# A change to a kernel

A Trainium2 kernel in Tile. Each change is traced through the code before it is run; then its result is given, and at the end why.

## The inputs

From the reference program:

~~~python
kernel_name = 'mk_seq_postln_d4_jaxref_r8_ac17f0'
~~~

The reference program's inputs, by name, type and shape:

~~~text
L0_attn_x: float32 [8, 256, 128]
L0_attn_ig_w: float32 [8, 16, 16]
L0_attn_ig_b: float32 [8, 16]
L0_attn_ag_w: float32 [8, 16, 16]
L0_attn_ag_b: float32 [8, 16]
L0_attn_a_param: float32 [128]
L0_ffn_wqkv: float32 [2, 128, 1536]
L0_ffn_q_scale: float32 [2, 64]
L0_ffn_k_scale: float32 [2, 64]
L0_ffn_wo: float32 [2, 512, 128]
L0_ffn_ln_g: float32 [2, 128]
L0_ffn_ln_b: float32 [2, 128]
L0_ffn_w1: float32 [2, 128, 682]
L0_ffn_b1: float32 [2, 682]
L0_ffn_w2: float32 [2, 341, 128]
L0_ffn_b2: float32 [2, 128]
L1_attn_W_in: float32 [128, 512]
L1_attn_conv_w: float32 [256, 1, 4]
L1_attn_conv_b: float32 [256]
L1_attn_W_xproj: float32 [256, 33]
L1_attn_w_dt: float32 [256]
L1_attn_b_dt: float32 [256]
L1_attn_A_log: float32 [256, 16]
L1_attn_D_param: float32 [256]
L1_attn_W_out: float32 [256, 128]
L1_ffn_w_router: float32 [128, 32]
L1_ffn_w_gate: float32 [32, 128, 128]
L1_ffn_w_up: float32 [32, 128, 128]
L1_ffn_w_down: float32 [32, 128, 128]
L2_attn_la_wqs: float32 [16, 128, 64]
L2_attn_la_wks: float32 [16, 128, 64]
L2_attn_la_wvs: float32 [16, 128, 64]
L2_attn_la_pw: float32 [1024, 128]
L2_attn_la_pb: float32 [128]
L2_attn_la_g: float32 [128]
L2_attn_la_b: float32 [128]
L2_attn_lf_w1: float32 [128, 512]
L2_attn_lf_b1: float32 [512]
L2_attn_lf_w2: float32 [512, 128]
L2_attn_lf_b2: float32 [128]
L2_attn_lf_g: float32 [128]
L2_attn_lf_b: float32 [128]
L2_attn_sa_wqs: float32 [16, 128, 64]
L2_attn_sa_wks: float32 [16, 128, 64]
L2_attn_sa_wvs: float32 [16, 128, 64]
L2_attn_sa_pw: float32 [1024, 128]
L2_attn_sa_pb: float32 [128]
L2_attn_sa_g: float32 [128]
L2_attn_sa_b: float32 [128]
L2_attn_pf_w1: float32 [128, 512]
L2_attn_pf_b1: float32 [512]
L2_attn_pf_w2: float32 [512, 128]
L2_attn_pf_b2: float32 [128]
L2_attn_pf_g: float32 [128]
L2_attn_pf_b: float32 [128]
L2_ffn_router_w: float32 [8, 128]
L2_ffn_rg: float32 [8, 128, 512]
L2_ffn_ru: float32 [8, 128, 512]
L2_ffn_rd: float32 [8, 512, 128]
L2_ffn_sg: float32 [128, 1024]
L2_ffn_su: float32 [128, 1024]
L2_ffn_sd: float32 [1024, 128]
L3_attn_w_qkv: float32 [128, 384]
L3_attn_w_o: float32 [128, 128]
L3_attn_log_xi: float32 [16]
L3_ffn_weight: float32 [128, 128]
L3_ffn_alpha: float32 [1]
L3_ffn_bias: float32 [128]
~~~

## The kernel

This version passes the check below. Parts that the changes do not touch are left out, as marked.

~~~python
from contextlib import ExitStack, contextmanager
import numpy as np
import concourse.bass as bass
import concourse.tile as tile
from concourse import mybir
from concourse.masks import make_identity
from concourse._compat import with_exitstack
F32 = mybir.dt.float32
BF = mybir.dt.bfloat16
I32 = mybir.dt.int32
AF = mybir.ActivationFunctionType
ALU = mybir.AluOpType
AX = mybir.AxisListType
PSUM = bass.MemoryType.PSUM
DRAM = bass.MemoryType.DRAM
P = 128
B = 8
S = 256
T = B * S
NT = T // P
EPS = 1e-5
NEG = -1.0e30
_V = {}
def _vcols():
    n = 0
    def add(name, k=1):
        nonlocal n
        _V[name] = n
        n += k
# ... lines 30 to 50 left out
    add("lxi", 16)
    add("alpha")
    add("bias")
    _V["n"] = n
_vcols()
_C = {}
_M = {}
def _tables():
    f = np.float32
    cols, n = [], 0
    def add(name, a):
        nonlocal n
        a = np.asarray(a, f)
        _C[name] = (n, n + a.shape[1])
        n += a.shape[1]
        cols.append(a)
# ... lines 67 to 73 left out
    sc = np.power(base[None, :], power[:, None]).astype(f)
    sc = np.concatenate([sc, sc], -1)
    cos, sin = np.cos(fr), np.sin(fr)
    sgn = np.concatenate([-np.ones(32, f), np.ones(32, f)])[None, :]
    tiles = lambda a: a.reshape(2, P, 64).transpose(1, 0, 2).reshape(P, P)
    add("rot", np.concatenate([tiles(a) for a in (cos * sc * f(2048.0), sin * sc * sgn * f(2048.0), cos / sc * f(256.0), sin / sc * sgn * f(256.0))], 1))
    inv3 = np.power(f(10000.0), -(np.arange(0, 8, 2, dtype=f) / f(8)))
    th = t[:, None] * inv3[None, :]
    c3, s3 = np.cos(th), np.sin(th)
    cc, ss = np.ones((P, S), f), np.zeros((P, S), f)
    for h in range(16):
        if (h % 4) >> 1 & 1:
            for m in range(4):
                for odd in range(2):
                    cc[8 * h + 2 * m + odd] = c3[:, m]
                    ss[8 * h + 2 * m + odd] = s3[:, m] if odd else -s3[:, m]
    add("c3", cc)
    add("s3", ss)
    i = np.arange(P)[:, None]
    add("dist", np.concatenate([abs(i - np.arange(P)[None]), abs(i + P - np.arange(S)[None])], 1))
    r = np.zeros((P, 4), f)
# ... lines 95 to 97 left out
    add("iota32", np.tile(np.arange(32, dtype=f) - 32, (P, 1)))
    add("iota8", np.tile(np.arange(8, dtype=f) - 8, (P, 1)))
# ... lines 100 to 103 left out
    mcols, m = [], 0
    def madd(name, a):
        nonlocal m
        a = np.asarray(a, f)
        _M[name] = (m, m + a.shape[1])
        m += a.shape[1]
        mcols.append(a)
    def mask(bad):
        return np.where(bad, f(NEG), f(0))
    k0, k1 = np.arange(P)[None], np.arange(S)[None]
    w = i % 64
    madd("band", np.concatenate([mask((i < k0) | (i > k0 + 64)), mask((k0 < w) | (k0 > w + 64))], 1))
    madd("causal", np.concatenate([mask(i < k0), mask(i + P < k1)], 1))
    madd("blk8", mask((i % 32) // 8 != k0[:, :32] // 8))
    madd("upto", (i <= k0).astype(f))
    _M["n"] = m
    return np.concatenate(cols, 1), np.concatenate(mcols, 1)
_TABLES = _tables()
def _layout(d):
# ... lines 123 to 126 left out
    vec = np.zeros((P, _V["n"]), f)
    def put(name, a):
        a = np.asarray(a).reshape(-1)
        k = (a.size + P - 1) // P
        for j in range(k):
            part = a[j * P : (j + 1) * P]
            vec[: part.size, _V[name] + j] = part
# ... lines 134 to 151 left out
    for m in ("lf", "pf"):
        for n in ("b1", "b2", "g", "b"):
            put(f"{m}_{n}", d[f"L2_attn_{m}_{n}"])
    put("lxi", np.repeat(d["L3_attn_log_xi"], P))
    put("alpha", np.repeat(d["L3_ffn_alpha"], P))
    put("bias", d["L3_ffn_bias"])
    out["vec"] = vec
    out["cst"], out["msk"] = _TABLES
# ... lines 160 to 165 left out
    def chunks(w):
        k = (w.shape[0] + P - 1) // P
        a = np.zeros((k * P, w.shape[1]), f)
        a[: w.shape[0]] = w
        return a.reshape(k, P, -1).transpose(1, 0, 2).reshape(P, -1)
# ... lines 171 to 195 left out
    return {k: np.ascontiguousarray(v) for k, v in out.items()}
def interleave(gens, depth, lag):
    gens, live, t0 = list(gens), [], 0.0
    while gens or live:
        while gens and len(live) < depth:
            live.append([t0, gens.pop(0)])
            t0 += lag
        g = min(live, key=lambda g: g[0])
        try:
            g[0] += next(g[1])
        except StopIteration:
            live.remove(g)
            t0 = g[0]
class _Kernel:
    def __init__(self, ctx, tc, ins, out):
        self.tc, self.nc, self.ins, self.out = tc, tc.nc, ins, out
        nc = self.nc
        pool = lambda name, bufs=1, **kw: ctx.enter_context(tc.tile_pool(name=name, bufs=bufs, **kw))
        self.pool = pool
        self.const = const = pool("const")
        self.xs = pool("xs", 2)
# ... lines 217 to 220 left out
        self.w0 = self.scope.enter_context(tc.tile_pool(name="w0", bufs=1)).tile([P, 2, n], F32, name="w_local")
        self.x = self.xs.tile([P, T], F32, tag="x", name="x_in")
        nc.sync.dma_start(self.x, ins["x"])
        self.wg = const.tile([P, 2, P], F32, name="wg")
        nc.sync.dma_start(self.wg, ins["wg"].rearrange("p (a b) -> p a b", a=2))
        self.vec = const.tile([P, _V["n"]], F32, name="vec")
        nc.sync.dma_start(self.vec, ins["vec"])
        ncst = _C["start"][0]
        self.cst = const.tile([P, ncst], F32, name="cst")
        nc.sync.dma_start(self.cst, ins["cst"][:, :ncst])
        self.msk = const.tile([P, _M["n"]], BF, name="msk")
        nc.gpsimd.dma_start(self.msk, ins["msk"])
        self.ident = const.tile([P, P], F32, name="ident")
        make_identity(nc, self.ident)
        self.identb = const.tile([P, P], BF, name="identb")
        nc.vector.tensor_copy(self.identb, self.ident)
        self.mean = const.tile([P, P], F32, name="mean")
        nc.gpsimd.memset(self.mean, 1.0 / P)
        self.onesb = const.tile([P, P], BF, name="onesb")
# ... lines 240 to 242 left out
        self.w1 = const.tile([P, ins["w1"].shape[1]], F32, name="w1")
        nc.sync.dma_start(self.w1, ins["w1"])
        self.w3 = const.tile([P, ins["w3"].shape[1]], F32, name="w3")
        nc.sync.dma_start(self.w3, ins["w3"])
    def v(self, name, j=0, n=1):
        c = _V[name] + j
        return self.vec[:, c : c + n]
    def c(self, name):
        a, b = _C[name]
        return self.cst[:, a:b]
    def m(self, name):
        a, b = _M[name]
        return self.msk[:, a:b]
    @contextmanager
    def banks(self, **tags):
        with self.tc.tile_pool(name="ps", bufs=1, space=PSUM) as self.ps:
            self.tags = tags
            yield
    def psum(self, tag="M", name="ps"):
        return self.ps.tile([P, 512], F32, tag=tag, name=name, bufs=self.tags[tag])
    def mm(self, out, lhsT, rhs, start=True, stop=True):
        return self.nc.tensor.matmul(out, lhsT, rhs, start=start, stop=stop)
    def exp_ln(self):
        i = self.nc.scalar.preload_act_table_set("natural_log_exp_and_others")
        self.tc.keep_in_program_order(i)
    def layernorm(self, pool, src, dst, g=None, b=None, eps=EPS, tag="ln", view=None):
        nc = self.nc
        n = src.shape[-1]
        mean = self.psum(name="ln_mean")[:, :n]
        self.mm(mean, self.mean, src)
        xc = pool.tile([P, n], F32, tag=tag + "xc", name="ln_xc")
        nc.vector.tensor_sub(xc, src, mean)
        sq = pool.tile([P, n], F32, tag=tag + "sq", name="ln_sq")
        nc.scalar.activation(sq, xc, AF.Square)
        var = self.psum(name="ln_var")[:, :n]
        self.mm(var, self.mean, sq)
        rs = pool.tile([P, n], F32, tag=tag + "rs", name="ln_rs")
        nc.scalar.activation(rs, var, AF.Ln, bias=eps)
        nc.scalar.activation(rs, rs, AF.Exp, scale=-0.5)
        view = view or (lambda a: a)
        if g is None:
            nc.vector.tensor_mul(dst, view(xc), view(rs))
        else:
            nc.vector.tensor_mul(xc, xc, rs)
            nc.vector.tensor_scalar(dst, view(xc), g, b, ALU.mult, ALU.add)
    def softmax(self, small, work, sc, groups, keys, tag):
        nc = self.nc
        nm = small.tile([P, groups], F32, tag="nm", name="nm")
        nc.vector.tensor_reduce(nm, sc, AX.X, ALU.max, negate=True)
        e = work.tile([P, groups, keys], F32, tag=tag, name="e")
        sm = small.tile([P, groups], F32, tag="sm", name="sm")
        for g in range(groups):
            nc.scalar.activation(e[:, g, :], sc[:, g, :], AF.Exp, bias=nm[:, g : g + 1], accum_out=sm[:, g : g + 1])
        rc = small.tile([P, groups], F32, tag="rc", name="rc")
        nc.vector.reciprocal(rc, sm)
        return e, rc
    def transposed(self, work, src, tag="pt"):
        pt = self.psum("B", "pt")
        for j in range(4):
            self.nc.tensor.transpose(pt[:, j * P : (j + 1) * P], src[:, j * P : (j + 1) * P], self.ident)
        sb = work.tile([P, 4, P], F32, tag=tag, name="ptsb")
        self.nc.any.tensor_copy(sb.rearrange("p a b -> p (a b)"), pt)
        return sb
    def rglru(self):
        nc, tc = self.nc, self.tc
        x = self.x
        y = self.xs.tile([P, T], F32, tag="x", name="x_rglru")
        with tc.tile_pool(name="l0", bufs=1) as w, tc.tile_pool(name="l0t", bufs=2) as wk:
            c1 = self.softplus(w, self.v("apar"), 1, "sp")
            nc.vector.tensor_scalar(c1, c1, -8.0, None, ALU.mult)
            c2 = w.tile([P, 1], F32, name="c2")
            nc.vector.tensor_scalar(c2, c1, 2.0, None, ALU.mult)
            start = w.tile([P, T], F32, name="start")
            nc.scalar.dma_start(start, self.ins["cst"][:, _C["start"][0] : _C["start"][1]])
            cont = w.tile([P, T], F32, name="cont")
            nc.gpsimd.memset(cont, 1.0)
            nc.gpsimd.memset(cont.rearrange("p (b s) -> p b s", b=B)[:, :, 0:1], 0.0)
            sh = w.tile([P, B, S], F32, name="sh")
            nc.gpsimd.memset(sh[:, :, 0:1], 0.0)
            gx = w.tile([P, T], F32, name="gx")
            ga = w.tile([P, T], F32, name="ga")
# ... lines 324 to 337 left out
            pp = w.tile([P, T], F32, name="pp")
# ... lines 339 to 350 left out
    def softplus(self, pool, src, n, tag, scale=1.0, bias=0.0):
        nc = self.nc
        e = pool.tile([P, n], F32, tag=tag + "e", name="sp_e")
        nc.scalar.activation(e, src, AF.Abs, scale=scale, bias=bias)
        nc.scalar.activation(e, e, AF.Exp, scale=-1.0)
        l = pool.tile([P, n], F32, tag=tag + "l", name="sp_l")
        nc.scalar.activation(l, e, AF.Ln, bias=1.0)
        t = pool.tile([P, n], F32, tag=tag + "t", name="sp_t")
# ... lines 359 to 361 left out
        nc.scalar.activation(t, src, AF.Relu, scale=scale, bias=bias)
        nc.vector.tensor_add(l, l, t)
        return l
    def shift(self, dst, src):
        nc = self.nc
        nc.gpsimd.tensor_copy(dst[0:64, :], src[0:64, :])
        nc.gpsimd.memset(dst[64:P, 0:1], 0.0)
        nc.vector.tensor_copy(dst[64:P, 1:S], src[64:P, 0 : S - 1])
    def local_qk(self, l, h, w, rot, work, small, pools):
        nc = self.nc
        ss = small.tile([P, 4, 8], F32, tag="ss", name="ss")
        rn = small.tile([P, 4, 8], F32, tag="rn", name="rn")
        ts = []
        for n in range(2):
            for t in range(2):
                ps = self.psum("Q", "qk")
                self.mm(ps, h[:, t * P : (t + 1) * P], w[:, l, 512 * n : 512 * (n + 1)])
                sq = work.tile([P, 8, 64], F32, tag="qsq", name="qsq")
                nc.scalar.activation(sq.rearrange("p a b -> p (a b)"), ps, AF.Square)
                nc.vector.tensor_reduce(ss[:, 2 * n + t, :], sq, AX.X, ALU.add)
                t1 = work.tile([P, 8, 64], F32, tag="t1", name="t1", bufs=3)
                t2 = work.tile([P, 8, 2, 32], F32, tag="t2", name="t2", bufs=3)
# ... lines 384 to 397 left out
            dst = pools.tile([P, 4, S], F32, tag="qk"[n], name="qk"[n])
# ... lines 399 to 419 left out
    def local_attention(self, l, h, w, rot, work, small, pools):
        nc = self.nc
        q, k, rn = yield from self.local_qk(l, h, w, rot, work, small, pools)
        v = pools.tile([P, 3, 512], F32, tag="v", name="v")
# ... lines 424 to 428 left out
        ot = pools.tile([P, 4, S], F32, tag="ot", name="ot")
        parts = (((0, P, 0, 0),), ((128, 64, 64, 1), (192, 64, 128, 2)))
        for t in range(2):
# ... lines 432 to 442 left out
            for j, sc in enumerate(scs):
                rq = rn[:, t, :].rearrange("p (g j) -> p j g", j=2)[:, j, :]
                nm = small.tile([P, 4], F32, tag="nm", name="nm")
                nc.vector.tensor_reduce(nm, sc, AX.X, ALU.max, negate=True)
                nc.vector.tensor_tensor(nm, nm, rq, ALU.mult)
                e = work.tile([P, 4, P], F32, tag="e", name="e", bufs=3)
                sm = small.tile([P, 4], F32, tag="sm", name="sm")
# ... lines 450 to 453 left out
                rc = small.tile([P, 4], F32, tag="rc", name="rc")
# ... lines 455 to 469 left out
    def local_block(self, l, x, w, rot, work, small, pools):
        nc = self.nc
        wo = w[:, l, 1536:2048].rearrange("p (c f) -> p c f", c=4)
        w1 = w[:, l, 2048:2730]
        w2 = w[:, l, 2730:3114].rearrange("p (c f) -> p c f", c=3)
        h = work.tile([P, S], F32, tag="h", name="h", bufs=3)
        self.shift(h, x)
        yield 1.0
        ot = yield from self.local_attention(l, h, w, rot, work, small, pools)
        ps = self.psum("M", "wo")
        for c in range(4):
            self.mm(ps[:, 0:S], wo[:, c, :], ot[:, c, :], c == 0, c == 3)
        x2 = work.tile([P, S], F32, tag="x2", name="x2", bufs=3)
        nc.vector.tensor_add(x2, ps[:, 0:S], x)
        h2 = work.tile([P, S], F32, tag="h2", name="h2")
# ... lines 485 to 488 left out
        ge = work.tile([P, 3, S], F32, tag="ge", name="ge")
        size = lambda c: min(P, 341 - c * P)
        gs = [self.psum("M", "g") for _ in range(2)]
# ... lines 492 to 498 left out
        ps = self.psum("M", "a")
# ... lines 500 to 505 left out
        ps = self.psum("M", "w2")
# ... lines 507 to 509 left out
        x3 = work.tile([P, S], F32, tag="x3", name="x3", bufs=3)
# ... lines 511 to 513 left out
    def local(self):
        nc, tc = self.nc, self.tc
        w = self.w0
        y = self.xs.tile([P, T], F32, tag="x", name="x_local")
        with (
            tc.tile_pool(name="lo1", bufs=1) as one,
            tc.tile_pool(name="lo", bufs=2) as work,
            tc.tile_pool(name="los", bufs=6) as small,
            tc.tile_pool(name="lop", bufs=2) as pools,
        ):
            rot = one.tile([P, 2, 4, 2, 64], F32, name="rot")
            scales = one.tile([P, 2, 4, 64], F32, name="scales")
# ... lines 526 to 530 left out
            def one_sequence(b):
                x = x0 = self.x[:, bass.ts(b, S)]
                for l in range(2):
                    x = yield from self.local_block(l, x, w, rot, work, small, pools)
                s = work.tile([P, S], F32, tag="h2", name="s")
                nc.vector.tensor_add(s, x, x0)
                self.layernorm(work, s, y[:, bass.ts(b, S)])
                yield 5.0
# ... lines 539 to 544 left out
        self.wf = self.fw.tile([P, 2, 1024], F32, name="w_ffn")
        nc.sync.dma_start(self.wf.rearrange("p l f -> p (l f)"), self.ins["wf"])
    def mamba(self):
# ... lines 548 to 551 left out
        y = self.xs.tile([P, T], F32, tag="x", name="x_mamba")
        with (
            tc.tile_pool(name="ma1", bufs=1) as one,
            tc.tile_pool(name="ma", bufs=2) as work,
            tc.tile_pool(name="mas", bufs=3) as scan,
        ):
            na = one.tile([P, 32], F32, name="na")
# ... lines 559 to 561 left out
            for i in range(4):
                d = one.tile([P, 2, S], F32, name=f"da{i}")
# ... lines 564 to 566 left out
            for i in range(4):
                cs = bass.ts(i, 512)
                xb = self.x[:, cs]
                xp = work.tile([P, 2, 2, S + 3], F32, tag="xp", name="xp")
                nc.gpsimd.memset(xp[:, :, :, 0:3], 0.0)
                sz = work.tile([P, 2, 512], F32, tag="sz", name="sz")
                xc = work.tile([P, 2, 512], F32, tag="xc", name="xc")
# ... lines 574 to 589 left out
                xs = work.tile([33, 512], F32, tag="xs", name="xs")
                nc.any.tensor_copy(xs, ps[0:33, :])
                def spread(row, tag):
                    ps = self.psum(tag, "spread")
                    self.mm(ps, self.ident[0:33, row : row + 1].to_broadcast([33, P]), xs)
                    return ps
# ... lines 596 to 598 left out
                u = work.tile([P, 2, 512], F32, tag="u", name="u")
# ... lines 600 to 604 left out
                for n in range(16):
                    bn = spread(1 + n, "A")
                    cn = spread(17 + n, "B")
                    for c in range(2):
# ... lines 609 to 612 left out
                        db = scan.tile([P, 512], F32, tag="db", name="db")
                        nc.vector.tensor_mul(db, u[:, c, :], bn)
                        hs = scan.tile([P, 512], F32, tag="hs", name="hs")
# ... lines 616 to 618 left out
                yg = work.tile([P, 2, 512], F32, tag="yg", name="yg")
# ... lines 620 to 625 left out
                s = work.tile([P, 512], F32, tag="s", name="s")
# ... lines 627 to 629 left out
    def first_best(self, pool, lg, iota, ne, tag):
# ... lines 631 to 633 left out
        mx = pool.tile([P, NT], F32, name=tag + "mx")
        nc.vector.tensor_reduce(mx, lg, AX.X, ALU.max)
        oh = pool.tile(shp, F32, name=tag + "oh")
        nc.vector.tensor_tensor(oh, lg, mx.unsqueeze(2).to_broadcast(shp), ALU.is_equal)
        nc.vector.tensor_tensor(oh, oh, io, ALU.mult)
        ix = pool.tile([P, NT], F32, name=tag + "ix")
# ... lines 640 to 642 left out
    def places(self, pool, sel, ne):
        nc = self.nc
        shp = [P, NT, ne]
        sb = pool.tile(shp, BF, name="selb")
# ... lines 647 to 653 left out
        pre = pool.tile(shp, F32, name="pre")
# ... lines 655 to 659 left out
    def slots(self, pool, pos_all, oh, ix, ne, cap, tag):
        nc = self.nc
        nc_rows = ne * cap
        t = pool.tile([P, NT, ne], F32, name=tag + "t")
        nc.vector.tensor_mul(t, pos_all, oh)
        pos = pool.tile([P, NT], F32, name=tag + "pos")
        nc.vector.tensor_reduce(pos, t, AX.X, ALU.add)
        ok = pool.tile([P, NT], F32, name=tag + "ok")
        nc.vector.tensor_scalar(ok, pos, float(cap), None, ALU.is_le)
        sl = pool.tile([P, NT], F32, name=tag + "sl")
        nc.vector.tensor_scalar(sl, ix, float(cap), float(nc_rows - 1), ALU.mult, ALU.add)
        nc.vector.tensor_add(sl, sl, pos)
        sc = pool.tile([P, NT], F32, name=tag + "sc")
        nc.vector.tensor_scalar(sc, ok, -100000.0, 100000.0, ALU.mult, ALU.add)
        nc.vector.tensor_add(sc, sc, sl)
        put = pool.tile([P, NT], I32, name=tag + "put")
        nc.vector.tensor_copy(put, sc)
        nc.vector.tensor_scalar(sl, sl, float(nc_rows - 1), None, ALU.min)
        get = pool.tile([P, NT], I32, name=tag + "get")
        nc.vector.tensor_copy(get, sl)
        return put, get, ok
    def token_rows(self, pool):
        rows = pool.tile([P, NT, P], F32, name="rows")
        for g in range(4):
            ps = self.psum("B", "rows")
            for j in range(4):
                self.nc.tensor.transpose(ps[:, j * P : (j + 1) * P], self.x[:, bass.ts(4 * g + j, P)], self.ident)
            self.nc.any.tensor_copy(rows[:, 4 * g : 4 * g + 4, :].rearrange("p a b -> p (a b)"), ps)
        return rows
    def dispatch(self, pool, rows, puts, nrows, name):
        nc = self.nc
        nb = nrows // P
        buf = self.dram.tile([nrows, P], F32, name=name)
        zero = pool.tile([P, nb, P], F32, name="zero")
        nc.gpsimd.memset(zero, 0.0)
        nc.sync.dma_start(buf.rearrange("(p a) d -> p a d", p=P), zero)
        for put in puts:
# ... lines 697 to 708 left out
        bt = pool.tile([P, nrows], F32, name="bt")
# ... lines 710 to 715 left out
    def gather(self, pool, buf, get, t, tag):
        r = pool.tile([P, P], F32, tag=tag, name="got")
        self.nc.gpsimd.indirect_dma_start(
            out=r,
            out_offset=None,
            in_=buf,
            in_offset=bass.IndirectOffsetOnAxis(ap=get[:, t : t + 1], axis=0),
        )
        return r
    def moe1(self):
        nc, tc = self.nc, self.tc
        E, CAP = 32, 80
        router = self.w1[:, 834:866]
        x = self.x
        y = self.xs.tile([P, T], F32, tag="x", name="x_moe1")
        def weights(g):
            w = self.wmoe.tile([P, 3, 4, P], F32, tag="w", name="w_moe1")
            for k, n in enumerate(("gate", "up", "down")):
                nc.sync.dma_start(w[:, k], self.ins[f"e1{n}"][4 * g : 4 * g + 4].rearrange("e h f -> h e f"))
            return w
        ws = [weights(g) for g in range(3)]
        with (
            tc.tile_pool(name="m1", bufs=1) as one,
            tc.tile_pool(name="m1w", bufs=3) as work,
            tc.tile_pool(name="raw", bufs=1) as raw,
        ):
            wr = raw.tile([P, 2, 4096], F32, name="w_attn")
# ... lines 743 to 747 left out
            lg = one.tile([P, NT, E], F32, name="lg")
# ... lines 749 to 754 left out
            gate = one.tile([P, NT], F32, name="gate")
# ... lines 756 to 761 left out
            ybuf = self.dram.tile([E * CAP, P], F32, name="ybuf1")
            yv = ybuf.rearrange("(e c) d -> c e d", c=CAP)
            for g in range(E // 4):
# ... lines 765 to 770 left out
                sg = work.tile([P, 4 * CAP], F32, tag="sg", name="sg")
# ... lines 772 to 776 left out
                ys = work.tile([CAP, 4, P], F32, tag="ys", name="ys")
# ... lines 778 to 780 left out
            for i in range(4):
# ... lines 782 to 788 left out
                s = work.tile([P, 512], F32, tag="s", name="s")
# ... lines 790 to 792 left out
    def fold(self, w, name, pool):
        nc = self.nc
        wqt, wkt, wvt, pw = (w[:, 1024 * j : 1024 * (j + 1)].rearrange("p (c f) -> p c f", c=8) for j in range(4))
        kq = pool.tile([P, 16, P], F32, name=name + "_kq")
        vp = pool.tile([P, 4, 4, P], F32, name=name + "_vp")
# ... lines 798 to 810 left out
        ps = self.psum(name="less")
        for c in range(8):
            self.mm(ps[:, :P], wvt[:, c, :], pw[:, c, :], c == 0, c == 7)
        res = pool.tile([P, P], F32, name=name + "_res")
        nc.vector.tensor_sub(res, self.ident, ps[:, :P])
        bias = pool.tile([P, P], F32, name=name + "_bias")
        nc.vector.tensor_scalar(bias, self.ident, self.v(name + "_pb"), None, ALU.mult)
        return kq, vp, res, bias
    def fold_layers(self, w):
        nc = self.nc
        self.ones = self.fw.tile([P, P], F32, name="ones")
        nc.gpsimd.memset(self.ones, 1.0)
        self.fws, self.fbs = [], []
        for l, (a, m) in enumerate((("la", "lf"), ("sa", "pf"))):
            self.fws.append(self.fold(w[:, l, :], a, self.fw))
            fb = self.fw.tile([P, P], F32, name=m + "_bias")
            nc.vector.tensor_scalar(fb, self.ident, self.v(m + "_b2"), None, ALU.mult)
            self.fbs.append(fb)
    def normed(self, ps, work, small, tag):
        nc = self.nc
        st = small.tile([P, 2, 6], F32, tag="st", name="st")
        mv = small.tile([P, 2, 2], F32, tag="mv", name="mv")
# ... lines 833 to 835 left out
        rs = small.tile([P, 2], F32, tag="rs", name="rs")
        nc.scalar.activation(rs, mv[:, :, 1], AF.Ln, bias=EPS)
        nc.scalar.activation(rs, rs, AF.Exp, scale=-0.5)
        z = work.tile([P, 2, P], F32, tag=tag, name="z")
# ... lines 840 to 842 left out
    def by_channel(self, z):
        zt = self.psum("B", "zt")
        for t in range(2):
            self.nc.tensor.transpose(zt[:, t * P : (t + 1) * P], z[:, t, :], self.ident)
        return zt[:, :S]
    def mha(self, x, fw, mask, name, work, small, pools):
        nc = self.nc
        kq, vp, res, bias = fw
        kp = []
        for g in range(4):
            k = pools.tile([P, 4, S], F32, tag="kp", name="kp", bufs=8)
# ... lines 854 to 861 left out
        rows = [slice(32 * c, 32 * c + 32) for c in range(4)]
        es = []
        for t in range(2):
# ... lines 865 to 873 left out
            nm = small.tile([P, 16], F32, tag="nm", name="nm")
            nc.vector.tensor_reduce(nm, sc3, AX.X, ALU.max)
            e = work.tile([P, 16, 32], F32, tag="e", name="e", bufs=4)
            nc.vector.tensor_tensor(e, sc3, nm.unsqueeze(2).to_broadcast([P, 16, 32]), ALU.subtract)
            nc.scalar.activation(e, e, AF.Exp)
            sm = small.tile([P, 16], F32, tag="sm", name="sm")
            nc.vector.tensor_reduce(sm, e, AX.X, ALU.add)
            rc = small.tile([P, 16], F32, tag="rc", name="rc")
# ... lines 882 to 886 left out
        for t in range(2):
            v = pools.tile([P, 4, 4, P], F32, tag="vs", name="vs", bufs=3)
# ... lines 889 to 909 left out
    def ffn(self, x, w, name, bias, work, small):
# ... lines 911 to 913 left out
        h = work.tile([P, 4, S], F32, tag="fh", name="fh")
# ... lines 915 to 932 left out
    def chunked(self):
        nc, tc = self.nc, self.tc
        w = self.wf
        y = self.xs.tile([P, T], F32, tag="x", name="x_chunked")
# ... lines 937 to 940 left out
        with (
            tc.tile_pool(name="ch", bufs=3) as work,
            tc.tile_pool(name="chs", bufs=6) as small,
            tc.tile_pool(name="chp", bufs=2) as pools,
        ):
            def affine(z, name, tag, view=None):
                zt = self.by_channel(z)
                x = work.tile([P, S], F32, tag=tag, name="x_" + name)
                src, dst = view(zt, x) if view else (zt, x)
                nc.vector.tensor_scalar(dst, src, self.v(name + "_g"), self.v(name + "_b"), ALU.mult, ALU.add)
                return x
            def one_sequence(b):
                cs = bass.ts(b, S)
                xb = self.x[:, cs]
                z = yield from self.mha(xb, self.fws[0], None, "la", work, small, pools)
                x1 = affine(z, "la", "x1")
                yield 1.0
                z = yield from self.ffn(x1, w[:, 0, :], "lf", self.fbs[0], work, small)
                x2 = affine(z, "lf", "x2", there)
                yield 1.0
                z = yield from self.mha(x2, self.fws[1], self.m("blk8"), "sa", work, small, pools)
                x3 = affine(z, "sa", "x1")
                yield 1.0
                z = yield from self.ffn(x3, w[:, 1, :], "pf", self.fbs[1], work, small)
                x4 = affine(z, "pf", "x2", back)
                yield 1.0
                out = self.psum("M", "out").rearrange("p (t d) -> p t d", t=4)
                for t in range(2):
                    self.mm(out[:, t, :], x4[:, t * P : (t + 1) * P], self.ident, True, False)
                    self.mm(out[:, t, :], xb[:, t * P : (t + 1) * P], self.ident, False, True)
                z = self.normed(out[:, 0:2, :], work, small, "z")
                yield 3.0
                nc.any.tensor_copy(y[:, cs], self.by_channel(z))
                yield 1.0
            interleave([one_sequence(b) for b in range(B)], 3, 18.0)
        self.x = y
    def moe2(self):
        nc, tc = self.nc, self.tc
        E, CAP = 8, 320
        router = self.w1[:, 866:874]
        x = self.x
        y = self.xs.tile([P, T], F32, tag="x", name="x_moe2")
        def weights(e):
            w = self.wmoe.tile([P, 3, 512], F32, tag="w", name="w_moe2")
            nc.sync.dma_start(w[:, 0, :], self.ins["e2rg"][e])
            nc.sync.dma_start(w[:, 1, :], self.ins["e2ru"][e])
            nc.sync.dma_start(w[:, 2, :].rearrange("p (c h) -> p c h", c=4), self.ins["e2rd"][e].rearrange("(c p) h -> p c h", p=P))
            return w
        ws = [weights(e) for e in range(3)]
        with (
            tc.tile_pool(name="m2", bufs=1) as one,
            tc.tile_pool(name="m2w", bufs=2) as work,
        ):
            wsh = one.tile([P, 3, 1024], F32, name="w_shared")
# ... lines 995 to 997 left out
            lg = one.tile([P, NT, E], F32, name="lg")
            ps = self.psum(name="lg")
            pss = self.psum(name="ssq")
            for t in range(NT):
                sq = work.tile([P, P], F32, tag="xsq", name="xsq")
# ... lines 1003 to 1005 left out
            rs = one.tile([P, NT], F32, name="rs")
# ... lines 1007 to 1012 left out
            sel = one.tile([P, NT, E], F32, name="sel")
# ... lines 1014 to 1026 left out
            ybuf = self.dram.tile([E * CAP, P], F32, name="ybuf2")
            for e in range(E):
                w = ws.pop(0) if ws else weights(e)
                xe = bt[:, e * CAP : (e + 1) * CAP]
                h = work.tile([P, 4, CAP], F32, tag="h", name="h")
# ... lines 1032 to 1037 left out
                ys = work.tile([P, 3, P], F32, tag="ys", name="ys")
# ... lines 1039 to 1048 left out
            for i in range(4):
                cs = bass.ts(i, 512)
                acc = self.psum(name="acc")
                for c in range(8):
# ... lines 1053 to 1055 left out
                    h = work.tile([P, 512], F32, tag="sh", name="sh")
# ... lines 1057 to 1059 left out
                s = one.tile([P, 512], F32, name=f"s{i}")
# ... lines 1061 to 1063 left out
            for i in range(4):
# ... lines 1065 to 1074 left out
                nc.vector.tensor_add(s, s, ps)
                self.layernorm(work, s, y[:, cs])
        self.x = y
    def typed(self):
        nc, tc = self.nc, self.tc
        wq, wk, wv = (self.w3[:, j * P : (j + 1) * P] for j in range(3))
        wqp, wkp = (self.w3[:, 384 + j * P : 384 + (j + 1) * P] for j in range(2))
        wo = self.w3[:, 640:768]
        y = self.xs.tile([P, T], F32, tag="x", name="x_typed")
        with (
            tc.tile_pool(name="ty1", bufs=1) as one,
            tc.tile_pool(name="ty", bufs=2) as work,
            tc.tile_pool(name="tys", bufs=4) as small,
        ):
            nxi = one.tile([P, 16], F32, name="nxi")
            nc.scalar.activation(nxi, self.v("lxi", 0, 16), AF.Exp)
            nc.vector.reciprocal(nxi, nxi)
            nc.vector.tensor_scalar(nxi, nxi, -1.0, None, ALU.mult)
            dg = one.tile([P, 8, P], F32, name="dg")
            for i in range(8):
                nc.vector.tensor_scalar(dg[:, i, :], self.ident, nxi[:, 2 * i + 1 : 2 * i + 2], None, ALU.mult)
            dist, causal, sel = self.c("dist"), self.m("causal"), self.c("sel4")
            for b in range(B):
                cs = bass.ts(b, S)
                xb = self.x[:, cs]
                rot = []
                for wt, wp in ((wq, wqp), (wk, wkp)):
                    ps = self.psum()
                    self.mm(ps[:, 0:S], wt, xb)
                    self.mm(ps[:, S:512], wp, xb)
                    t1 = work.tile([P, S], F32, tag=f"t{len(rot)}", name="t1")
                    nc.vector.tensor_mul(t1, ps[:, 0:S], self.c("c3"))
                    t2 = work.tile([P, S], F32, tag="t2", name="t2")
                    nc.vector.tensor_mul(t2, ps[:, S:512], self.c("s3"))
                    nc.gpsimd.tensor_add(t1, t1, t2)
                    rot.append(t1)
                q, k = rot
                qm = work.tile([P, 4, S], F32, tag="qm", name="qm")
                for r in range(4):
                    nc.vector.tensor_scalar(qm[:, r, :], q, sel[:, r : r + 1], None, ALU.mult)
                v = work.tile([P, 2, P], F32, tag="v", name="v")
                ps = self.psum()
                for t in range(2):
                    self.mm(ps[:, t * P : (t + 1) * P], xb[:, t * P : (t + 1) * P], wv)
                nc.any.tensor_copy(v.rearrange("p a b -> p (a b)"), ps[:, 0:S])
                otr = self.psum(name="otr")
                for t in range(2):
                    keys = P * (t + 1)
                    per = 512 // keys
                    off = slice(0, P) if t == 0 else slice(P, P + S)
                    mask = causal[:, off].unsqueeze(1).to_broadcast([P, per, keys])
                    qs = slice(t * P, (t + 1) * P)
                    o = self.psum(name="o")
                    rcs = small.tile([P, 16], F32, tag="rcs", name="rcs")
                    for h0 in range(0, 16, per):
                        rows = slice(32 * (h0 // 4), 32 * (h0 // 4) + 32)
                        sc = self.psum("A", "sc").rearrange("p (g k) -> p g k", g=per)
                        self.mm(sc, self.identb, mask, True, False)
                        for g in range(per):
                            h = h0 + g
                            if h % 2:
                                self.mm(sc[:, g, :], dg[:, h // 2, :], dist[:, off], False, False)
                            self.mm(sc[:, g, :], qm[rows, h % 4, qs], k[rows, 0:keys], False, g == per - 1)
                        e, rc = self.softmax(small, work, sc, per, keys, "e")
                        nc.vector.tensor_copy(rcs[:, h0 : h0 + per], rc)
                        pt = self.transposed(work, e.rearrange("p g k -> p (g k)"))
                        for g in range(per):
                            h = h0 + g
                            for kt in range(t + 1):
                                self.mm(o[:, 8 * h : 8 * h + 8], pt[:, g * (t + 1) + kt, :], v[:, kt, 8 * h : 8 * h + 8], kt == 0, kt == t)
                    on = work.tile([P, 16, 8], F32, tag="on", name="on")
                    nc.vector.tensor_tensor(on, o[:, 0:P].rearrange("p (h d) -> p h d", h=16), rcs.unsqueeze(2).to_broadcast([P, 16, 8]), ALU.mult)
                    nc.tensor.transpose(otr[:, qs], on.rearrange("p h d -> p (h d)"), self.ident)
                ot = work.tile([P, S], F32, tag="ot", name="ot")
                nc.any.tensor_copy(ot, otr[:, 0:S])
                ps = self.psum()
                self.mm(ps[:, 0:S], wo, ot)
                s = work.tile([P, S], F32, tag="s", name="s")
                nc.vector.tensor_add(s, ps[:, 0:S], xb)
                self.layernorm(work, s, y[:, cs])
        self.x = y
    def ternary(self):
        nc, tc = self.nc, self.tc
        wt = self.w3[:, 768:896]
        with tc.tile_pool(name="te1", bufs=1) as one, tc.tile_pool(name="te", bufs=2) as work:
            ab = one.tile([P, 1], F32, name="ab")
            nc.vector.tensor_reduce(ab, wt, AX.X, ALU.add, apply_absolute_value=True)
            ps = self.psum()
            self.mm(ps[:, 0:1], self.mean, ab)
            th = one.tile([P, 1], F32, name="th")
            nc.vector.tensor_scalar(th, ps[:, 0:1], 1.0 / P, 0.7, ALU.mult, ALU.mult)
            nth = one.tile([P, 1], F32, name="nth")
            nc.vector.tensor_scalar(nth, th, -1.0, None, ALU.mult)
            lo = one.tile([P, P], F32, name="lo")
            nc.vector.tensor_scalar(lo, wt, nth, self.v("alpha"), ALU.is_lt, ALU.mult)
            we = one.tile([P, P], F32, name="we")
            nc.vector.tensor_scalar(we, wt, th, self.v("alpha"), ALU.is_gt, ALU.mult)
            nc.vector.tensor_sub(we, we, lo)
            for i in range(4):
                cs = bass.ts(i, 512)
                ps = self.psum()
                self.mm(ps, we, self.x[:, cs])
                s = work.tile([P, 512], F32, tag="s", name="s")
                nc.vector.scalar_tensor_tensor(s, ps, self.v("bias"), self.x[:, cs], ALU.add, ALU.add)
                z = work.tile([P, 512], F32, tag="z", name="z")
                self.layernorm(work, s, z)
                nc.sync.dma_start(self.out[:, cs], z)
BANKS = {"local": dict(Q=2, T=1, A=2, B=1, M=2), "chunked": dict(K=3, A=2, B=1, M=2)}
STAGES = ("rglru", "local", "mamba", "moe1", "chunked", "moe2", "typed", "ternary")
@with_exitstack
def kernel_body(ctx: ExitStack, tc: tile.TileContext, ins, out, stages=STAGES):
    k = _Kernel(ctx, tc, ins, out)
    for s in stages:
        with k.banks(**BANKS.get(s, dict(A=2, B=2, M=4))):
            getattr(k, s)()
    if stages[-1] != "ternary":
        k.nc.sync.dma_start(out, k.x)
def kernel(**inputs):
    import concourse.bacc as _bacc
    from concourse.bass_utils import run_bass_kernel_spmd as _run
    nc = _bacc.Bacc("TRN2", target_bir_lowering=False, num_devices=1)
    arrays = {f"in_{n}_dram": a for n, a in _layout(inputs).items()}
    ins = {
        n[3:-5]: nc.dram_tensor(n, a.shape, mybir.dt.from_np(a.dtype), kind="ExternalInput").ap() for n, a in arrays.items()
    }
    out = nc.dram_tensor("out_0_dram", (P, T), F32, kind="ExternalOutput").ap()
    with tile.TileContext(nc) as tc:
        kernel_body(tc, ins, out)
    r = _run(nc, [arrays], core_ids=[0])
    return np.ascontiguousarray(np.asarray(r.results[0]["out_0_dram"]).T).reshape(B, S, P)
~~~

## The check

Each version is built for the chip and then run in the instruction-level simulator with its race detector on. The run must end, and the outputs must be finite and agree with the reference within bounds. A version can fail by a data race, a semaphore race, a deadlock, NaN or inf, wrong values, a read of memory that it has not written, or a refusal by the build. The simulator fills memory that was never written with NaN and refuses most reads of bytes that still belong to an earlier tile. Tile gives a tile its slot at its first write; tiles of one tag take their slots in the order in which the code first writes them, while other ready work may be reordered; a deadlock over slots is found when the kernel is built. The race detector takes semaphore waits and drains, with what follows from them, as order. Queue order serves between TensorE's matmuls and transposes, except in the row-tile case below; on another engine it does not order a compute instruction's write after an earlier compute instruction's read, whatever the distance. It also counts as data races, when nothing orders them, two engines on one PSUM bank and 32-partition quadrant, reads included; two matmuls from different row tiles of one tiling mode into one bank and quadrant; and two Pool instructions in which different Q7 cores both read or both write the same 16 partitions, the cores being counted from each operand's start partition. A wait on an engine's compute instruction covers its earlier compute instructions. Most reads of SBUF or PSUM bytes last written under another tensor's name are refused, padding included.

## Change 1, to the kernel above

~~~diff
--- before.py
+++ after.py
@@ -48,7 +48,7 @@
         add(f"{m}_b1", 4)
         for name in ("b2", "g", "b"):
             add(f"{m}_{name}")
-    add("lxi", 16)
+    add("lxi", 2)
     add("alpha")
     add("bias")
     _V["n"] = n
@@ -90,7 +90,7 @@
     add("c3", cc)
     add("s3", ss)
     i = np.arange(P)[:, None]
-    add("dist", np.concatenate([abs(i - np.arange(P)[None]), abs(i + P - np.arange(S)[None])], 1))
+    add("place", np.where(i % 32 == 0, np.arange(S)[None] - P, 0))
     r = np.zeros((P, 4), f)
     for p in range(P):
         r[p, (p // 8) % 4] = 8.0 ** -0.5
@@ -110,10 +110,10 @@
         mcols.append(a)
     def mask(bad):
         return np.where(bad, f(NEG), f(0))
-    k0, k1 = np.arange(P)[None], np.arange(S)[None]
+    k0 = np.arange(P)[None]
     w = i % 64
     madd("band", np.concatenate([mask((i < k0) | (i > k0 + 64)), mask((k0 < w) | (k0 > w + 64))], 1))
-    madd("causal", np.concatenate([mask(i < k0), mask(i + P < k1)], 1))
+    madd("causal", mask(i < k0))
     madd("blk8", mask((i % 32) // 8 != k0[:, :32] // 8))
     madd("upto", (i <= k0).astype(f))
     _M["n"] = m
@@ -152,7 +152,7 @@
     for m in ("lf", "pf"):
         for n in ("b1", "b2", "g", "b"):
             put(f"{m}_{n}", d[f"L2_attn_{m}_{n}"])
-    put("lxi", np.repeat(d["L3_attn_log_xi"], P))
+    vec[::32, _V["lxi"] : _V["lxi"] + 2] = d["L3_attn_log_xi"].reshape(4, 4)[:, 1::2]
     put("alpha", np.repeat(d["L3_ffn_alpha"], P))
     put("bias", d["L3_ffn_bias"])
     out["vec"] = vec
@@ -1075,120 +1075,143 @@
                 nc.vector.tensor_add(s, s, ps)
                 self.layernorm(work, s, y[:, cs])
         self.x = y
+    def ternary_weights(self, pool):
+        nc = self.nc
+        wt = self.w3[:, 768:896]
+        ab = pool.tile([P, 1], F32, name="ab")
+        nc.vector.tensor_reduce(ab, wt, AX.X, ALU.add, apply_absolute_value=True)
+        ps = self.psum()
+        self.mm(ps[:, 0:1], self.mean, ab)
+        th = pool.tile([P, 1], F32, name="th")
+        nc.vector.tensor_scalar(th, ps[:, 0:1], 1.0 / P, 0.7, ALU.mult, ALU.mult)
+        nth = pool.tile([P, 1], F32, name="nth")
+        nc.vector.tensor_scalar(nth, th, -1.0, None, ALU.mult)
+        lo = pool.tile([P, P], F32, name="lo")
+        nc.vector.tensor_scalar(lo, wt, nth, self.v("alpha"), ALU.is_lt, ALU.mult)
+        we = pool.tile([P, P], F32, name="we")
+        nc.vector.tensor_scalar(we, wt, th, self.v("alpha"), ALU.is_gt, ALU.mult)
+        nc.vector.tensor_sub(we, we, lo)
+        return we
+    def typed_attention(self, xb, vm, decay, ones, work, small):
+        nc = self.nc
+        rot = []
+        for n in range(2):
+            ps = self.psum("M", "proj")
+            self.mm(ps[:, 0:S], self.w3[:, n * P : (n + 1) * P], xb)
+            self.mm(ps[:, S:512], self.w3[:, 384 + n * P : 384 + (n + 1) * P], xb)
+            t1 = work.tile([P, S], F32, tag="qk"[n], name="qk"[n])
+            nc.vector.tensor_mul(t1, ps[:, 0:S], self.c("c3"))
+            t2 = work.tile([P, S], F32, tag="t2", name="t2")
+            nc.vector.tensor_mul(t2, ps[:, S:512], self.c("s3"))
+            nc.gpsimd.tensor_add(t1, t1, t2)
+            rot.append(t1)
+            yield 1.5
+        q, k = rot
+        km = work.tile([P, 4, S], F32, tag="km", name="km")
+        nc.gpsimd.tensor_tensor(
+            km, k.unsqueeze(1).to_broadcast([P, 4, S]), self.c("sel4").unsqueeze(2).to_broadcast([P, 4, S]), ALU.mult
+        )
+        ps = self.psum("M", "v")
+        for t in range(2):
+            self.mm(ps[:, t * P : (t + 1) * P], xb[:, t * P : (t + 1) * P], self.w3[:, 256:384])
+            nc.vector.tensor_copy(
+                vm[:, t].rearrange("p (r x) -> p r x", r=4)[:, :, 0:P].rearrange("p r (g e) -> p r g e", g=4)[:, :, :, 0:8],
+                ps[:, t * P : (t + 1) * P].rearrange("p (g r d) -> p r g d", g=4, r=4),
+            )
+        yield 2.0
+        o = self.psum("O", "o")
+        grp = [slice(32 * g, 32 * g + 32) for g in range(4)]
+        units = [(t, rs, gs) for t, rs in ((0, (0, 4)), (1, (0, 2)), (1, (2, 4))) for gs in ((0, 1), (2, 3))]
+        def scores(t, rs, gs):
+            qs, keys = slice(t * P, (t + 1) * P), P * (t + 1)
+            nr = rs[1] - rs[0]
+            scs = [self.psum("A", "sc").rearrange("p (r k) -> p r k", r=nr) for _ in gs]
+            for g, sc in zip(gs, scs):
+                self.mm(sc, q[grp[g], qs], km[grp[g], rs[0] : rs[1], 0:keys], True, False)
+            for g, sc in zip(gs, scs):
+                self.mm(sc[:, 1::2, :], ones[grp[g], :], decay[grp[g], rs[0] // 2 : rs[1] // 2, 0:keys], False, False)
+            for g, sc in zip(gs, scs):
+                self.mm(sc[:, :, keys - P : keys], self.identb, self.m("causal").unsqueeze(1).to_broadcast([P, nr, P]), False, True)
+            return scs
+        def attend(t, rs, gs, scs):
+            keys, nr = P * (t + 1), rs[1] - rs[0]
+            es = []
+            for sc in scs:
+                e, rc = self.softmax(small, work, sc, nr, keys, "e")
+                nc.gpsimd.tensor_tensor(e, e, rc.unsqueeze(2).to_broadcast([P, nr, keys]), ALU.mult)
+                es.append(e)
+            yield 3.0
+            pts = [self.transposed(work, e.rearrange("p g k -> p (g k)")) for e in es]
+            for j in range(4):
+                r, kt = rs[0] + j // (t + 1), j % (t + 1)
+                for g, pt in zip(gs, pts):
+                    self.mm(
+                        o[grp[g], t * P : (t + 1) * P],
+                        vm[:, kt, r * P + 32 * g : r * P + 32 * g + 32],
+                        pt[:, j, :],
+                        r == 0 and kt == 0,
+                        r == 3 and kt == t,
+                    )
+            yield 2.0
+        ahead = scores(*units[0])
+        yield 1.5
+        for i, u in enumerate(units):
+            scs = ahead
+            if i + 1 < len(units):
+                ahead = scores(*units[i + 1])
+                yield 1.0
+            yield from attend(*u, scs)
+        return o[:, 0:S]
     def typed(self):
         nc, tc = self.nc, self.tc
-        wq, wk, wv = (self.w3[:, j * P : (j + 1) * P] for j in range(3))
-        wqp, wkp = (self.w3[:, 384 + j * P : 384 + (j + 1) * P] for j in range(2))
-        wo = self.w3[:, 640:768]
-        y = self.xs.tile([P, T], F32, tag="x", name="x_typed")
         with (
             tc.tile_pool(name="ty1", bufs=1) as one,
             tc.tile_pool(name="ty", bufs=2) as work,
-            tc.tile_pool(name="tys", bufs=4) as small,
+            tc.tile_pool(name="tys", bufs=6) as small,
         ):
-            nxi = one.tile([P, 16], F32, name="nxi")
-            nc.scalar.activation(nxi, self.v("lxi", 0, 16), AF.Exp)
-            nc.vector.reciprocal(nxi, nxi)
-            nc.vector.tensor_scalar(nxi, nxi, -1.0, None, ALU.mult)
-            dg = one.tile([P, 8, P], F32, name="dg")
-            for i in range(8):
-                nc.vector.tensor_scalar(dg[:, i, :], self.ident, nxi[:, 2 * i + 1 : 2 * i + 2], None, ALU.mult)
-            dist, causal, sel = self.c("dist"), self.m("causal"), self.c("sel4")
-            for b in range(B):
+            we = self.ternary_weights(one)
+            ix = one.tile([P, 2], F32, name="ix")
+            nc.scalar.activation(ix, self.v("lxi", 0, 2), AF.Exp, scale=-1.0)
+            decay = one.tile([P, 2, S], F32, name="decay")
+            for i in range(2):
+                nc.vector.tensor_scalar(decay[:, i, :], self.c("place"), ix[:, i : i + 1], None, ALU.mult)
+            ones = one.tile([P, P], F32, name="ones_typed")
+            nc.gpsimd.memset(ones, 1.0)
+            vms = []
+            for i in range(2):
+                vm = one.tile([P, 2, 544], F32, name=f"vm{i}")
+                nc.gpsimd.memset(vm, 0.0)
+                vms.append(vm)
+            def one_sequence(b):
                 cs = bass.ts(b, S)
                 xb = self.x[:, cs]
-                rot = []
-                for wt, wp in ((wq, wqp), (wk, wkp)):
-                    ps = self.psum()
-                    self.mm(ps[:, 0:S], wt, xb)
-                    self.mm(ps[:, S:512], wp, xb)
-                    t1 = work.tile([P, S], F32, tag=f"t{len(rot)}", name="t1")
-                    nc.vector.tensor_mul(t1, ps[:, 0:S], self.c("c3"))
-                    t2 = work.tile([P, S], F32, tag="t2", name="t2")
-                    nc.vector.tensor_mul(t2, ps[:, S:512], self.c("s3"))
-                    nc.gpsimd.tensor_add(t1, t1, t2)
-                    rot.append(t1)
-                q, k = rot
-                qm = work.tile([P, 4, S], F32, tag="qm", name="qm")
-                for r in range(4):
-                    nc.vector.tensor_scalar(qm[:, r, :], q, sel[:, r : r + 1], None, ALU.mult)
-                v = work.tile([P, 2, P], F32, tag="v", name="v")
-                ps = self.psum()
-                for t in range(2):
-                    self.mm(ps[:, t * P : (t + 1) * P], xb[:, t * P : (t + 1) * P], wv)
-                nc.any.tensor_copy(v.rearrange("p a b -> p (a b)"), ps[:, 0:S])
-                otr = self.psum(name="otr")
-                for t in range(2):
-                    keys = P * (t + 1)
-                    per = 512 // keys
-                    off = slice(0, P) if t == 0 else slice(P, P + S)
-                    mask = causal[:, off].unsqueeze(1).to_broadcast([P, per, keys])
-                    qs = slice(t * P, (t + 1) * P)
-                    o = self.psum(name="o")
-                    rcs = small.tile([P, 16], F32, tag="rcs", name="rcs")
-                    for h0 in range(0, 16, per):
-                        rows = slice(32 * (h0 // 4), 32 * (h0 // 4) + 32)
-                        sc = self.psum("A", "sc").rearrange("p (g k) -> p g k", g=per)
-                        self.mm(sc, self.identb, mask, True, False)
-                        for g in range(per):
-                            h = h0 + g
-                            if h % 2:
-                                self.mm(sc[:, g, :], dg[:, h // 2, :], dist[:, off], False, False)
-                            self.mm(sc[:, g, :], qm[rows, h % 4, qs], k[rows, 0:keys], False, g == per - 1)
-                        e, rc = self.softmax(small, work, sc, per, keys, "e")
-                        nc.vector.tensor_copy(rcs[:, h0 : h0 + per], rc)
-                        pt = self.transposed(work, e.rearrange("p g k -> p (g k)"))
-                        for g in range(per):
-                            h = h0 + g
-                            for kt in range(t + 1):
-                                self.mm(o[:, 8 * h : 8 * h + 8], pt[:, g * (t + 1) + kt, :], v[:, kt, 8 * h : 8 * h + 8], kt == 0, kt == t)
-                    on = work.tile([P, 16, 8], F32, tag="on", name="on")
-                    nc.vector.tensor_tensor(on, o[:, 0:P].rearrange("p (h d) -> p h d", h=16), rcs.unsqueeze(2).to_broadcast([P, 16, 8]), ALU.mult)
-                    nc.tensor.transpose(otr[:, qs], on.rearrange("p h d -> p (h d)"), self.ident)
+                o = yield from self.typed_attention(xb, vms[b % 2], decay, ones, work, small)
                 ot = work.tile([P, S], F32, tag="ot", name="ot")
-                nc.any.tensor_copy(ot, otr[:, 0:S])
-                ps = self.psum()
-                self.mm(ps[:, 0:S], wo, ot)
+                nc.any.tensor_copy(ot, o)
+                ps = self.psum("M", "wo")
+                self.mm(ps[:, 0:S], self.w3[:, 640:768], ot)
                 s = work.tile([P, S], F32, tag="s", name="s")
                 nc.vector.tensor_add(s, ps[:, 0:S], xb)
-                self.layernorm(work, s, y[:, cs])
-        self.x = y
-    def ternary(self):
-        nc, tc = self.nc, self.tc
-        wt = self.w3[:, 768:896]
-        with tc.tile_pool(name="te1", bufs=1) as one, tc.tile_pool(name="te", bufs=2) as work:
-            ab = one.tile([P, 1], F32, name="ab")
-            nc.vector.tensor_reduce(ab, wt, AX.X, ALU.add, apply_absolute_value=True)
-            ps = self.psum()
-            self.mm(ps[:, 0:1], self.mean, ab)
-            th = one.tile([P, 1], F32, name="th")
-            nc.vector.tensor_scalar(th, ps[:, 0:1], 1.0 / P, 0.7, ALU.mult, ALU.mult)
-            nth = one.tile([P, 1], F32, name="nth")
-            nc.vector.tensor_scalar(nth, th, -1.0, None, ALU.mult)
-            lo = one.tile([P, P], F32, name="lo")
-            nc.vector.tensor_scalar(lo, wt, nth, self.v("alpha"), ALU.is_lt, ALU.mult)
-            we = one.tile([P, P], F32, name="we")
-            nc.vector.tensor_scalar(we, wt, th, self.v("alpha"), ALU.is_gt, ALU.mult)
-            nc.vector.tensor_sub(we, we, lo)
-            for i in range(4):
-                cs = bass.ts(i, 512)
-                ps = self.psum()
-                self.mm(ps, we, self.x[:, cs])
-                s = work.tile([P, 512], F32, tag="s", name="s")
-                nc.vector.scalar_tensor_tensor(s, ps, self.v("bias"), self.x[:, cs], ALU.add, ALU.add)
-                z = work.tile([P, 512], F32, tag="z", name="z")
-                self.layernorm(work, s, z)
-                nc.sync.dma_start(self.out[:, cs], z)
-BANKS = {"local": dict(Q=2, T=1, A=2, B=1, M=2), "chunked": dict(K=3, A=2, B=1, M=2)}
-STAGES = ("rglru", "local", "mamba", "moe1", "chunked", "moe2", "typed", "ternary")
+                yield 2.0
+                self.layernorm(work, s, s)
+                yield 4.0
+                ps = self.psum("M", "lin")
+                self.mm(ps[:, 0:S], we, s)
+                s2 = work.tile([P, S], F32, tag="s2", name="s2")
+                nc.vector.scalar_tensor_tensor(s2, ps[:, 0:S], self.v("bias"), s, ALU.add, ALU.add)
+                yield 2.0
+                self.layernorm(work, s2, s2)
+                nc.sync.dma_start(self.out[:, cs], s2)
+                yield 4.0
+            interleave([one_sequence(b) for b in range(B)], 2, 20.0)
+BANKS = {"local": dict(Q=2, T=1, A=2, B=1, M=2), "chunked": dict(K=3, A=2, B=1, M=2), "typed": dict(A=4, B=1, O=1, M=2)}
+STAGES = ("rglru", "local", "mamba", "moe1", "chunked", "moe2", "typed")
 @with_exitstack
 def kernel_body(ctx: ExitStack, tc: tile.TileContext, ins, out, stages=STAGES):
     k = _Kernel(ctx, tc, ins, out)
     for s in stages:
         with k.banks(**BANKS.get(s, dict(A=2, B=2, M=4))):
             getattr(k, s)()
-    if stages[-1] != "ternary":
-        k.nc.sync.dma_start(out, k.x)
 def kernel(**inputs):
     import concourse.bacc as _bacc
     from concourse.bass_utils import run_bass_kernel_spmd as _run
~~~

### Trace

1. The hunks, in order.
- `_vcols`: `lxi` shrinks from 16 columns to 2.
- `_tables`: `dist` becomes `place` [128,256], nonzero only on rows 0, 32, 64, 96. `causal` becomes one [128,128] mask, and `k1` goes.
- `_layout`: `vec[::32, ...]` takes the 4×2 odd-head values.
- New `ternary_weights`: tiles `ab`, `th`, `nth`, `lo`, `we` and one `M` bank.
- New `typed_attention`: SBUF tags `qk`, `t2`, `km`, `e`, `pt`, `nm`, `sm`, `rc`; PSUM tags `M`, `A`, `B`, `O`.
- `typed` becomes a generator per sequence, two live at once with lag 20.0, and fuses the ternary layer, ending in `nc.sync.dma_start(self.out[:, cs], s2)`.
- `BANKS["typed"]` is `A=4, B=1, O=1, M=2`. `STAGES` loses `ternary`, and the fallback store goes.

2. Does the decay still mean the same? The old term is -|i-k|/xi over keys k ≤ i, that is k/xi - i/xi; the second part is constant per row and cancels in softmax. The new one is (k-128)·exp(-lxi). `ones[grp[g], :]` against `decay[grp[g], ...]` sums 32 rows, of which only row 32g is nonzero. Head 4g+r with odd r uses column r//2 of `reshape(4, 4)[:, 1::2]`. For `rs=(2,4)`, `decay[..., 1:2, ...]` goes to `sc[:, 1::2, :]`, which is r=3. The shapes [128,1,256] agree, and for t=0 they are [128,2,128]. The values hold.

3. Is the mask right with `causal` cut to 128 columns? For t=0 it covers keys 0 to 127. For t=1 it lands on `keys - P : keys` = 128 to 255, and keys 0 to 127 are all allowed. It is right.

4. Does the score accumulation survive? The first matmul of each `sc` writes all 512 columns with start=True, and the later two add into columns whose bits are set. Units take gs (0,1) or (2,3), and each g has its own bank, so row tiles 0 and 1 do not share one. Within a bank, the q and ones matmuls use the same row tile, and the identity matmul is K=128, another tiling mode. A later unit's row tile enters a recycled bank only after softmax has read it. No conflict appears here.

5. Does `vm` place the heads correctly? The write view splits 544 into 4×136, keeps 128, and so hits column 136r + 32g + d = 128r + 32g + 8r + d. The read window `r * P + 32 * g` of width 32 sees this at row 8r + d, and only head (g,r) falls inside it, since 8r + d < 32. The largest write is 408+96+7 = 511. The zeros come from the memset of each `vm`, and later sequences overwrite only the same positions. Row 32g+8r+d of `o` is channel 8(4g+r)+d, as `wo` expects.

6. Do the `o` groups disturb each other? Output partitions 32g to 32g+31 are quadrant g. For quadrant 0, unit 0 runs t=0 for r=0..3, start at r=0 and stop at r=3. Unit 2 then starts t=1, which clears the bits of the whole bank in quadrant 0 but not data, as the Trainium skill's PSUM page states. Unit 4 continues t=1 with r=2,3 and no start. The t=0 sums are complete by then. Values are sound.

7. Engines: the Pool operations (`km`, `e` times `rc`, `t1` plus `t2`) have SBUF operands only. `vm` copies read PSUM on VectorE. PSUM banks total 4+1+1+2 = 8, which fits. The in-place `self.layernorm(work, s, s)` reads `src` before its closing multiply of `xc` by `rs` into `dst`, so that is legal.

8. Now the single `O` bank with two live sequences. When does each sequence first write and last read `o`? Virtual times from the yields, sequence 0: 1.5+1.5+2.0 = 5.0, scores of unit 0; 6.5, scores of unit 1; 7.5, softmax u0; 10.5, attend u0 with its first write of `o`. Each later unit adds 6 until the last, so pt/o work falls at 10.5, 16.5, 22.5, 28.5 and 34.5, and the last unit, which skips `yield 1.0`, at 39.5. The copy `nc.any.tensor_copy(ot, o)` is written at 41.5.

9. Sequence 1 starts at 20.0 (`t0 += lag`). Its softmax u0 is at 27.5 and its attend u0 at 30.5. So in code order its two `self.transposed(...)` calls and its first `o` matmuls come after sequence 0's u3 (28.5) and before sequence 0's u4 (34.5) and u5 (39.5).

10. Does reordering rescue this? The slot of sequence 1's `o` (`O=1`) is free only after sequence 0's `ot` copy, which needs sequence 0's u4 and u5 matmuls. Those matmuls are themselves not bound behind the blocked ones, since other ready work may move ahead. The question is whether they can become ready.

11. They need `pt[:, j, :]`, the SBUF copies from `transposed`: `sb = work.tile([P, 4, P], F32, tag=tag, name="ptsb")`, tag `"pt"`, in pool `ty` with `bufs=2`, with no own `bufs`. Each unit makes two, one per g, before any of its `o` matmuls. Slot order of the tag, by code: ..., sequence 0 u3 (two tiles), sequence 1 u0 (two), sequence 0 u4 (two). First writes of one tag keep that order, so u4's copies cannot go before sequence 1 u0's.

12. After u3's matmuls free both slots, sequence 1 u0's two copies take them; nothing about `o` blocks the copies. They are released only when the matmuls into sequence 1's `o` have read them. Those wait for the `O` slot. The cycle: sequence 1's `o` matmuls wait for sequence 0's `ot` copy; the copy waits for sequence 0's u4 matmuls; these wait for u4's `ptsb`; these wait for the slots held by sequence 1 u0; those wait for sequence 1's `o` matmuls. Both slots are taken by one unit, so no spare slot opens the ring.

13. Could the interleaving place the calls differently? `g = min(live, key=lambda g: g[0])` is deterministic. At 30.5 both generators tie, and the first picked is sequence 0, which then only issues `scores` of unit 5; its next step is softmax u4 at 31.5. Sequence 1's attend still precedes 34.5. The cycle stands on every schedule.

14. Weighing: arithmetic, masks, bank counts and operand rules hold as traced. The one fault is the slot cycle between `O` (one buffer) and `pt` (two buffers), certain and found while the kernel is built, before any value or race can be judged. The forecast is a deadlock.

Verdict before the run: it deadlocks (chance of passing: 5 in 100).

### Result

The version deadlocked.

~~~text
DeadlockException: Deadlock detected!
Tile o_13008 (needed by I-13109, InstMatmult from kernel.py::264) is waiting for a slot of tag 'O' of pool 'ps' (bufs=1); all of that tag's slots are held by o_12816.
Tile pt_13172 (needed by I-13173, InstMatmult from kernel.py::302) is waiting for a slot of tag 'B' of pool 'ps' (bufs=1); all of that tag's slots are held by pt_13165.
Tile ptsb_13170 (needed by I-13171, BassInstAnyTensorCopy from kernel.py::304) is waiting for a slot of tag 'pt' of pool 'ty' (bufs=2); all of that tag's slots are held by ptsb_13100, ptsb_13107.
Tile e_13156 (needed by I-13158, InstActivation from kernel.py::295) is waiting for a slot of tag 'e' (without tag= or offset=, a tile's tag is its name) of pool 'ty' (bufs=2); all of that tag's slots are held by e_13128, e_13145.
Tile sc_13136 (needed by I-13138, InstMatmult from kernel.py::264) is waiting for a slot of tag 'A' of pool 'ps' (bufs=4); all of that tag's slots are held by sc_13036, sc_13087, sc_13088, sc_13135.
If the tiles on a line above must be live at the same time, raise bufs= for their tag or give some of them another tag.
  line 1224, in kernel: with tile.TileContext(nc) as tc:
~~~

## Trying a fix

Steps 9 to 12 found it: `o_13008` waits for the `O` slot of `o_12816`, while `ptsb_13170` waits for `ptsb_13100` and `ptsb_13107`. A repair must give each live sequence its own `O` bank within eight; `M` can spare one.

~~~diff
--- before.py
+++ after.py
@@ -1205,5 +1205,5 @@
                 yield 4.0
             interleave([one_sequence(b) for b in range(B)], 2, 20.0)
-BANKS = {"local": dict(Q=2, T=1, A=2, B=1, M=2), "chunked": dict(K=3, A=2, B=1, M=2), "typed": dict(A=4, B=1, O=1, M=2)}
+BANKS = {"local": dict(Q=2, T=1, A=2, B=1, M=2), "chunked": dict(K=3, A=2, B=1, M=2), "typed": dict(A=4, B=1, O=2, M=1)}
 STAGES = ("rglru", "local", "mamba", "moe1", "chunked", "moe2", "typed")
 @with_exitstack
~~~

Sequence b+2 starts only after b has ended, so two `O` banks suffice. Each `M` tile's last read precedes the next `M` tile in the code, so one bank suffices; the total stays 4+1+2+1 = 8. The risk is `A`: scores run ahead in both sequences. Softmax order u3, u0, u4, u1, u5 against score order u3, u4, u0, u1, u5 never needs more than two units at once, so a pass is likely. Chance of passing: 86 in 100.

The patched version passed the check.

The pass confirms one `O` bank per live sequence and the count for `A` under this interleaving; it does not prove that `M=1` was the only bank to give up. The word "must" in the try is too strict: enough `pt` slots to hold the later sequence's waiting units while the earlier one finishes could also open the ring (not run). The patch cures the fault for the check and keeps both sequences live, though it was not run on a chip. It gives up one `M` bank, so projections, layer norms and closing matmuls of the two sequences take turns in the other.

## Why change 1 failed

The statement of the check gives the deciding rule: tiles of one tag are first written in code order, so ready work of the earlier sequence cannot take a staging slot ahead of the later one. Before the change, `for b in range(B)` wrote each sequence out to its end before the next, so every accumulator had its last read before a later sequence's tiles came in the code. Moving the `self.psum("O", "o")` call should change nothing alone, since a slot is given at the first write (not run).

On a chip. The build stops while the instructions are being ordered, so no program exists and nothing reaches a chip.

The trace in hindsight. Steps 8 to 12 decided it, and the message bears out their ring. Recounted, 5.0, 10.5, 28.5, 30.5, 34.5 and 39.5 hold, as do the eight banks and the largest `vm` column, 511. Step 1 lists `qk` as one tag, but `tag="qk"[n]` gives the two tags `q` and `k`; nothing rested on it. The patched version keeps the arithmetic of steps 2 to 6 unchanged, so its pass supports those too.

To carry over. When interleaved sequences each hold a PSUM accumulator across several units, count its tag's buffers against the number of live sequences. Then see whether a later sequence's staging tiles can fill a shared tag that the earlier sequence still needs to finish.
